# Retuned constants of the static schedule that interleaves row-max, score, value-sum and output-turn work in causal attention

A Trainium2 kernel in raw Bass, reviewed for correctness before it was run.

## The reference

~~~python
import numpy as np
import jax
import jax.numpy as jnp
def _softmax(x, axis=-1):
    return jax.nn.softmax(x, axis=axis)
def _gelu(x):
    return jax.nn.gelu(x, approximate=True)
def _silu(x):
    return jax.nn.silu(x)
def _sigmoid(x):
    return jax.nn.sigmoid(x)
def _layernorm(x, axis=-1, eps=1e-05):
    m = jnp.mean(x, axis=axis, keepdims=True)
    v = jnp.var(x, axis=axis, keepdims=True)
    return (x - m) / jnp.sqrt(v + eps)
def _scatter_add(tgt, idx, src, axis=0):
    return tgt.at[idx].add(src)
def _segment_sum(src, seg, n):
    return jax.ops.segment_sum(src, seg, n)
kernel_name = 'mk_seq_preln_d1_jaxref_r4_5abbea'
def setup_inputs(seed: int=0):
    np.random.seed(seed)
    _w = jnp.asarray
    def _L0_attn_setup():
        import jax, jax.numpy as jnp
        import numpy as np
        import math
        B, T, C = (2, 512, 256)
        H, L = (16, 64)
        DH = C // H
        DHE = DH // 2
        THETA = 10000.0
        def _rope_cache(t, dim):
            inv_freq = 1.0 / THETA ** (jnp.arange(0, dim, 2, dtype=jnp.float32) / dim)
            freqs = jnp.arange(t, dtype=jnp.float32)[:, None] * inv_freq[None, :]
            emb = jnp.concatenate((freqs, freqs), axis=-1)
            return (jnp.cos(emb), jnp.sin(emb))
        def _apply_rope(x, cos, sin):
            x1 = x[..., 0::2]
            x2 = x[..., 1::2]
            rot = jnp.stack((-x2, x1), axis=-1).reshape(x.shape)
            return x * cos[None, None] + rot * sin[None, None]
        key = jax.random.key(seed)
        ks = jax.random.split(key, 10)
        s = 0.02
        return {'x': jax.random.normal(ks[0], (B, T, C), jnp.float32), 'Wq_down': jax.random.normal(ks[1], (C, H * L), jnp.float32) * s, 'Wk_down': jax.random.normal(ks[2], (C, H * L), jnp.float32) * s, 'Wv_down': jax.random.normal(ks[3], (C, H * L), jnp.float32) * s, 'Wq_up_c': jax.random.normal(ks[4], (L, DHE), jnp.float32) * s, 'Wq_up_e': jax.random.normal(ks[5], (L, DHE), jnp.float32) * s, 'Wk_up_c': jax.random.normal(ks[6], (L, DHE), jnp.float32) * s, 'Wk_up_e': jax.random.normal(ks[7], (L, DHE), jnp.float32) * s, 'Wv_up': jax.random.normal(ks[8], (L, DH), jnp.float32) * s, 'Wc': jax.random.normal(ks[9], (C, C), jnp.float32) * s}
    _L0_attn_in = _L0_attn_setup()
    def _L0_ffn_setup():
        import jax, jax.numpy as jnp
        import numpy as np
        HIDDEN = 256
        NUM_EXPERTS = 8
        TOP_K = 2
        B, S = (4, 256)
        key = jax.random.key(seed)
        ks = jax.random.split(key, 8)
        H, E = (HIDDEN, NUM_EXPERTS)
        sc = lambda fan_in: 1.0 / np.sqrt(fan_in)
        x = jax.random.normal(ks[0], (B, S, H), dtype=jnp.float32)
        Wr = jax.random.uniform(ks[1], (H, E), minval=-sc(H), maxval=sc(H), dtype=jnp.float32)
        br = jax.random.uniform(ks[2], (E,), minval=-sc(H), maxval=sc(H), dtype=jnp.float32)
        W1 = jax.random.uniform(ks[3], (E, H, 2 * H), minval=-sc(H), maxval=sc(H), dtype=jnp.float32)
        b1 = jax.random.uniform(ks[4], (E, 2 * H), minval=-sc(H), maxval=sc(H), dtype=jnp.float32)
        W2 = jax.random.uniform(ks[5], (E, 2 * H, H), minval=-sc(2 * H), maxval=sc(2 * H), dtype=jnp.float32)
        b2 = jax.random.uniform(ks[6], (E, H), minval=-sc(2 * H), maxval=sc(2 * H), dtype=jnp.float32)
        return {'x': x, 'Wr': Wr, 'br': br, 'W1': W1, 'b1': b1, 'W2': W2, 'b2': b2}
    _L0_ffn_in = _L0_ffn_setup()
    _d = {'L0_attn_x': _L0_attn_in['x'], 'L0_attn_Wq_down': _L0_attn_in['Wq_down'], 'L0_attn_Wk_down': _L0_attn_in['Wk_down'], 'L0_attn_Wv_down': _L0_attn_in['Wv_down'], 'L0_attn_Wq_up_c': _L0_attn_in['Wq_up_c'], 'L0_attn_Wq_up_e': _L0_attn_in['Wq_up_e'], 'L0_attn_Wk_up_c': _L0_attn_in['Wk_up_c'], 'L0_attn_Wk_up_e': _L0_attn_in['Wk_up_e'], 'L0_attn_Wv_up': _L0_attn_in['Wv_up'], 'L0_attn_Wc': _L0_attn_in['Wc'], 'L0_ffn_Wr': _L0_ffn_in['Wr'], 'L0_ffn_br': _L0_ffn_in['br'], 'L0_ffn_W1': _L0_ffn_in['W1'], 'L0_ffn_b1': _L0_ffn_in['b1'], 'L0_ffn_W2': _L0_ffn_in['W2'], 'L0_ffn_b2': _L0_ffn_in['b2']}
    _x0 = _d['L0_attn_x']
    _d['L0_attn_x'] = jax.random.normal(jax.random.fold_in(jax.random.key(seed), 1), (4, 2048, 256), dtype=_x0.dtype)
    del _x0
    return _d
def reference(L0_attn_x, L0_attn_Wq_down, L0_attn_Wk_down, L0_attn_Wv_down, L0_attn_Wq_up_c, L0_attn_Wq_up_e, L0_attn_Wk_up_c, L0_attn_Wk_up_e, L0_attn_Wv_up, L0_attn_Wc, L0_ffn_Wr, L0_ffn_br, L0_ffn_W1, L0_ffn_b1, L0_ffn_W2, L0_ffn_b2):
    def _L0_attn_ref(x, Wq_down, Wk_down, Wv_down, Wq_up_c, Wq_up_e, Wk_up_c, Wk_up_e, Wv_up, Wc):
        import jax, jax.numpy as jnp
        import numpy as np
        import math
        B, T, C = (2, 512, 256)
        H, L = (16, 64)
        DH = C // H
        DHE = DH // 2
        THETA = 10000.0
        def _rope_cache(t, dim):
            inv_freq = 1.0 / THETA ** (jnp.arange(0, dim, 2, dtype=jnp.float32) / dim)
            freqs = jnp.arange(t, dtype=jnp.float32)[:, None] * inv_freq[None, :]
            emb = jnp.concatenate((freqs, freqs), axis=-1)
            return (jnp.cos(emb), jnp.sin(emb))
        def _apply_rope(x, cos, sin):
            x1 = x[..., 0::2]
            x2 = x[..., 1::2]
            rot = jnp.stack((-x2, x1), axis=-1).reshape(x.shape)
            return x * cos[None, None] + rot * sin[None, None]
        b, t, c = x.shape
        q_lat = (x @ Wq_down).reshape(b, t, H, L)
        k_lat = (x @ Wk_down).reshape(b, t, H, L)
        v_lat = (x @ Wv_down).reshape(b, t, H, L)
        q_c = jnp.einsum('bthl,ld->bhtd', q_lat, Wq_up_c)
        q_e = jnp.einsum('bthl,ld->bhtd', q_lat, Wq_up_e)
        k_c = jnp.einsum('bthl,ld->bhtd', k_lat, Wk_up_c)
        k_e = jnp.einsum('bthl,ld->bhtd', k_lat, Wk_up_e)
        v = jnp.einsum('bthl,ld->bhtd', v_lat, Wv_up)
        cos, sin = _rope_cache(t, DHE)
        q = jnp.concatenate([q_c, _apply_rope(q_e, cos, sin)], axis=-1)
        k = jnp.concatenate([k_c, _apply_rope(k_e, cos, sin)], axis=-1)
        scale = 1.0 / math.sqrt(DH)
        scores = jnp.einsum('bhqd,bhkd->bhqk', q, k) * scale
        causal = jnp.tril(jnp.ones((t, t), dtype=bool))
        scores = jnp.where(causal[None, None], scores, -jnp.inf)
        att = jax.nn.softmax(scores, axis=-1)
        y = jnp.einsum('bhqk,bhkd->bhqd', att, v)
        y = y.transpose(0, 2, 1, 3).reshape(b, t, c)
        return y @ Wc
    def _L0_ffn_ref(x, Wr, br, W1, b1, W2, b2):
        import jax, jax.numpy as jnp
        import numpy as np
        HIDDEN = 256
        NUM_EXPERTS = 8
        TOP_K = 2
        B, S = (4, 256)
        B_, S_, H = x.shape
        xf = x.reshape(-1, H)
        logits = xf @ Wr + br
        topk_w, topk_idx = jax.lax.top_k(logits, TOP_K)
        topk_w = jax.nn.softmax(topk_w, axis=-1)
        gate = jnp.sum(jax.nn.one_hot(topk_idx, NUM_EXPERTS, dtype=xf.dtype) * topk_w[..., None], axis=1)
        h = jax.nn.relu(jnp.einsum('th,ehf->etf', xf, W1) + b1[:, None, :])
        y = jnp.einsum('etf,efh->eth', h, W2) + b2[:, None, :]
        out = jnp.einsum('te,eth->th', gate, y)
        return out.reshape(B_, S_, H)
    x = L0_attn_x
    x = x + _L0_attn_ref(_layernorm(x, axis=-1), L0_attn_Wq_down, L0_attn_Wk_down, L0_attn_Wv_down, L0_attn_Wq_up_c, L0_attn_Wq_up_e, L0_attn_Wk_up_c, L0_attn_Wk_up_e, L0_attn_Wv_up, L0_attn_Wc)
    x = x + _L0_ffn_ref(_layernorm(x, axis=-1), L0_ffn_Wr, L0_ffn_br, L0_ffn_W1, L0_ffn_b1, L0_ffn_W2, L0_ffn_b2)
    return x
_drawn_inputs = setup_inputs
def setup_inputs(seed=0):
    import zlib
    import numpy as np
    out = dict(_drawn_inputs(seed))
    spreads = {}
    factors = {'L0_attn_Wq_down': 8.0,
     'L0_attn_Wk_down': 8.0,
     'L0_attn_Wv_down': 8.0,
     'L0_attn_Wq_up_c': 8.0,
     'L0_attn_Wq_up_e': 8.0,
     'L0_attn_Wk_up_c': 8.0,
     'L0_attn_Wk_up_e': 8.0,
     'L0_attn_Wv_up': 8.0,
     'L0_attn_Wc': 8.0,
     'L0_ffn_b1': 39.026,
     'L0_ffn_b2': 21.235,
     'L0_ffn_br': 8.0,
     'L0_ffn_W1': 2.785}
    for name, (base, spread) in spreads.items():
        noise = np.random.default_rng([zlib.crc32(name.encode()), seed]).standard_normal(out[name].shape)
        drawn = base * np.exp(spread * noise) if base else spread * noise
        out[name] = jnp.asarray(drawn.astype(out[name].dtype))
    for name, factor in factors.items():
        out[name] = (out[name] * factor).astype(out[name].dtype)
    return out
~~~

## The kernel before

This version passed the check below.

Parts that the change does not touch are left out, as marked.

~~~python
from contextlib import ExitStack
import math
import concourse.bass as bass
from concourse import mybir
P = 128
B, T, C = 4, 2048, 256
H, L, DH = 16, 64, 16
DHE = DH // 2
E, F = 8, 512
EPS = 1e-5
TB = 512
TILES = TB // P
CH = T // TB
NB = B * CH
QT = T // P
CC = C // P
HP = H // 2
GH = 4
HG = H // GH
NG = B * HG
VW = DH + 1
PARTS = 2
PRIMED = 1
ALU = mybir.AluOpType
ACT = mybir.ActivationFunctionType
AX = mybir.AxisListType
# ... lines 27 to 30 left out
RSQRT_MAGIC = float(0x5F3759DF)
# ... lines 32 to 57 left out
LN_STEPS = 5 + 9
# ... lines 59 to 76 left out
def project(nc, x, downs, ups, rope_cos, rope_sin, parts_dram, v_dram):
    NDOWN = 3
    with ExitStack() as ctx:
        def sb(name, shape, dt):
            return ctx.enter_context(nc.sbuf_tensor(name, shape, dt))
        def sem(name):
            return ctx.enter_context(nc.semaphore(name))
        def bank(name):
            return ctx.enter_context(nc.psum_tensor(name, [P, 512], F32))
# ... lines 86 to 144 left out
        PROJ = [(0, 0), (1, 0), (0, 1), (1, 1)]
# ... lines 146 to 167 left out
                        sp.wait_ge(plain_made, 2 * n + 2 + PRIMED)
                    if i == 2:
                        sp.wait_ge(turned_split, 2 * n + 2 + PRIMED)
                    to = parts_dram[t, :, half, :, :, bass.ds(n * TB, TB)]
                    sp.dma_start(to.rearrange("s j h n -> (j h) s n"),
                                 parts[:, u, i, :, :].bitcast(F32)).then_inc(parts_out[u], 16)
                sp.wait_ge(v_copied, 2 * n + 2 + PRIMED)
                sp.dma_start(v_dram[:, :, bass.ds(n * TILES, TILES), :, :].rearrange("a p j h d -> p a (j h d)"),
                             v_out[:, u, :, :, :, :].rearrange("p a j h d -> p a (j h d)")).then_inc(v_stored[u], 16)
            with sp.Fori(0, NB // 2 - 1) as k:
                for u in range(2):
                    sp.wait_ge(xn_made, 2 * k + u + 1)
                    load_x(2 * k + 2 + u, u)
                    store(2 * k + u, u)
            for u in range(2):
                store(NB - 2 + u, u)
            for u in range(2):
                sp.wait_ge(parts_out[u], NB // 2 * 4 * 16 + 16 * PRIMED)
                sp.wait_ge(v_stored[u], NB // 2 * 16 + 16 * PRIMED)
        @block.gpsimd
        def _(pool):
            pool.sem_inc(turned_split, PRIMED)
            nc.gpsimd.memset(up[:, :, :, :, :], 0.0).then_inc(up_clear, 1)
            nc.gpsimd.memset(up_v[:, :, :], 0.0).then_inc(up_clear, 1)
            make_identity(nc, pool, ident, ident_made)
            nc.gpsimd.memset(v_out[:, :, :, :, :, :], 1.0).then_inc(ones_set, 1)
            for table, src in ((cos, rope_cos), (sin, rope_sin)):
                pool.dma_start(table[:, :], src).then_inc(rope_in, 16)
            pool.wait_ge(rope_in, 2 * 16)
            with pool.Fori(0, B) as b:
                with pool.Fori(0, CH // 2) as c2:
                    for u in range(2):
                        n = (b * (CH // 2) + c2) * 2 + u
                        for i in range(2):
                            pool.wait_ge(swap_made, 2 * n + i + 1)
                            pool.sem_inc(pool_alone, 1)
                            nc.gpsimd.tensor_tensor(out=swapped[:, i, :], in0=swapped[:, i, :],
                                                    in1=sin[:, bass.ds((c2 * 2 + u) * TB, TB)],
                                                    op=ALU.mult).then_inc(sine_made, 1)
                        for i in range(2):
                            pool.wait_ge(part1_made, 4 * n + i + 3)
                            nc.gpsimd.tensor_tensor(out=parts[:, u, 2 + i, 1, :], in0=turned[:, i, :],
                                                    in1=parts[:, u, 2 + i, 0, :].bitcast(F32),
                                                    op=ALU.subtract).then_inc(turned_split, 1)
        @block.scalar
        def _(act):
            act.sem_inc(raw_copied, PRIMED)
            act.sem_inc(v_copied, PRIMED)
            for g in range(NDOWN * 4):
                act.wait_ge(down_turned, g + 1)
                nc.scalar.copy(down_t[:, g // 4, 2 * (g % 4):2 * (g % 4) + 2, :].rearrange("p a n -> p (a n)"),
                               ps_p[g % 4][:, :]).then_inc(down_copied, 1)
            for m in range(NDOWN):
                act.wait_ge(folded, m + 1)
                nc.scalar.copy(w_hi[:, m, :, :].rearrange("p a n -> p (a n)"), ps_p[m][:, :]).then_inc(w_hi_made, 1)
            act.wait_ge(ones_set, 1)
            def turn_rows(n, u, k):
                for a in range(CC):
                    act.wait_ge(xt_turned, CC * n + a + 1 + PRIMED)
                    nc.scalar.copy(xt_hi[:, u, a, :], ps_t[a][:, :]).then_inc(xt_hi_made, 1)
            def body(n, u, k, start_next):
                act.wait_ge(parts_out[u], k * (4 * 16) + 16 * PRIMED)
                act.wait_ge(v_stored[u], k * 16 + 16 * PRIMED)
                for i in range(2):
                    act.wait_ge(projected, 4 * n + i + 1)
                    nc.scalar.copy(parts[:, u, i, 0, :], ps_p[i][:, :]).then_inc(part1_made, 1)
                act.wait_ge(raw_read, 2 * n + PRIMED)
                for i in range(2):
                    act.wait_ge(projected, 4 * n + i + 3)
                    nc.scalar.copy(raw[:, i, :], ps_p[2 + i][:, :]).then_inc(raw_copied, 1)
                for j in range(2):
                    act.wait_ge(v_projected, 2 * n + j + 1)
                    for s in range(2):
                        last = nc.scalar.copy(
                            v_out[:, u, :, 2 * j + s, :, 0:DH],
                            ps_v[j][:, s * C:(s + 1) * C].rearrange("p (a h d) -> p a h d", a=HG, h=GH))
                    last.then_inc(v_copied, 1)
                start_next()
                for i in range(2):
                    act.wait_ge(turned_made, 2 * n + i + 1)
                    nc.scalar.copy(parts[:, u, 2 + i, 0, :], turned[:, i, :]).then_inc(part1_made, 1)
            pipeline(act, turn_rows, body)
        @block.vector
        def _(dve):
            for s in (raw_read, plain_made, xt_lo_made):
                dve.sem_inc(s, PRIMED)
            def fold_low():
                for m in range(NDOWN):
                    dve.wait_ge(w_hi_made, m + 1)
                    nc.vector.tensor_tensor(out=w_lo[:, m, :, :].rearrange("p a n -> p (a n)"), in0=ps_p[m][:, :],
                                            in1=w_hi[:, m, :, :].bitcast(F32).rearrange("p a n -> p (a n)"),
                                            op=ALU.subtract).then_inc(w_made, 1)
                dve.wait_ge(rope_in, 2 * 16)
            def normalise(n, u, k):
                steps = Steps(dve, dve_step, n * LN_STEPS)
                dve.wait_ge(x_in[u], 16 * k + 16)
                layer_norm_stats(nc, steps, xin[:, u, :, :], stats, mv, var, rstd, tmp, dve_alone)
                dve.wait_ge(xt_turned, CC * n + PRIMED)
                for j in range(TILES):
                    last = nc.vector.tensor_scalar(xn[:, u, j, :], xin[:, u, j, :], mv[:, j, 0:1],
                                                   rstd[:, j:j + 1], ALU.subtract, ALU.mult)
                last.then_inc(xn_made, 1)
                if isinstance(n, int) and n == 0:
                    fold_low()
            def body(n, u, k, start_next):
                for a in range(CC):
                    dve.wait_ge(xt_hi_made, CC * n + a + 1)
                    nc.vector.tensor_tensor(out=xt_lo[:, u, a, :], in0=ps_t[a][:, :],
                                            in1=xt_hi[:, u, a, :].bitcast(F32),
                                            op=ALU.subtract).then_inc(xt_lo_made, 1)
                start_next()
                dve.wait_ge(turned_split, 2 * n + PRIMED)
                dve.sem_inc(dve_alone, 1)
                for i in range(2):
                    dve.wait_ge(raw_copied, 2 * n + i + 1 + PRIMED)
                    dve.sem_inc(dve_alone, 1)
                    nc.vector.stream_shuffle(swapped[:, i, :], raw[:, i, :],
                                             [j ^ H for j in range(32)]).then_inc(swap_made, 1)
                    nc.vector.tensor_tensor(out=turned[:, i, :], in0=raw[:, i, :],
                                            in1=cos[:, bass.ds(n % CH * TB, TB)],
                                            op=ALU.mult).then_inc(raw_read, 1)
                for i in range(2):
                    dve.wait_ge(part1_made, 4 * n + i + 1)
                    nc.vector.tensor_tensor(out=parts[:, u, i, 1, :], in0=ps_p[i][:, :],
                                            in1=parts[:, u, i, 0, :].bitcast(F32),
                                            op=ALU.subtract).then_inc(plain_made, 1)
                for i in range(2):
                    dve.wait_ge(raw_read, 2 * n + i + 1 + PRIMED)
                    dve.wait_ge(sine_made, 2 * n + i + 1)
                    nc.vector.tensor_tensor(out=turned[:, i, :], in0=turned[:, i, :],
                                            in1=swapped[:, i, :], op=ALU.add).then_inc(turned_made, 1)
            pipeline(dve, normalise, body)
        @block.tensor
        def _(pe):
            pe.sem_inc(xt_turned, PRIMED)
            pe.wait_ge(ident_made, 2)
            pe.wait_ge(downs_in, NDOWN * 16)
            for g in range(NDOWN * 4):
                if g >= 4:
                    pe.wait_ge(down_copied, g - 3)
                for s in range(2):
                    pair = 2 * (g % 4) + s
                    for a in range(CC):
                        at = s * C + a * P
                        last = nc.tensor.transpose(ps_p[g % 4][:, at:at + P],
                                                   down[:, g // 4, a, pair * P:(pair + 1) * P], ident[:, :])
                last.then_inc(down_turned, 1)
            pe.wait_ge(down_copied, NDOWN * 4)
            pe.wait_ge(ups_in, 5 * 2 * 16)
            for m in range(NDOWN):
                for a in range(CC):
                    for pair in range(HP):
                        to = ps_p[m][:, a * C:(a + 1) * C]
                        if m < 2:
                            to = to.rearrange("p (f j h) -> p f j h", f=2, j=DHE)[:, :, :, 2 * pair:2 * pair + 2]
                        else:
                            to = to[:, pair * 2 * DH:(pair + 1) * 2 * DH]
                        last = nc.tensor.matmul(to, down_t[:, m, pair, a * P:(a + 1) * P],
                                                up[:, m, :, :, :].rearrange("p f h j -> p f j h") if m < 2 else
                                                up_v[:, :, :].rearrange("p h d -> p (h d)"),
                                                start=(a == 0 and pair == 0), stop=(a == 1 and pair == HP - 1),
                                                skip_group_check=True)
                last.then_inc(folded, 1)
            pe.wait_ge(w_made, NDOWN)
            with pe.Fori(0, NB // 2) as k:
                for u in range(2):
                    n = 2 * k + u
                    pe.wait_ge(xn_made, n + 1)
                    pe.wait_ge(xt_lo_made, CC * n + PRIMED)
                    for a in range(CC):
                        for j in range(TILES):
                            last = nc.tensor.transpose(ps_t[a][:, j * P:(j + 1) * P],
                                                       xn[:, u, j, a * P:(a + 1) * P], ident[:, :])
                        last.then_inc(xt_turned, 1)
                    pe.wait_ge(xt_lo_made, CC * n + CC + PRIMED)
                    for i, (m, half) in enumerate(PROJ):
                        pe.wait_ge(plain_made if i < 2 else raw_copied, 2 * n + PRIMED)
                        for a in range(CC):
                            cols = slice(half * P, (half + 1) * P)
                            last = three_products(nc, ps_p[i][:, :],
                                                  (w_hi[:, m, a, cols], w_lo[:, m, a, cols]),
                                                  (xt_hi[:, u, a, :], xt_lo[:, u, a, :]), a == 0, a == CC - 1)
                        last.then_inc(projected, 1)
                    pe.wait_ge(v_copied, 2 * n + PRIMED)
                    for j in range(TILES):
                        for a in range(CC):
                            cols = slice(j * P, (j + 1) * P)
                            last = three_products(nc, ps_v[j // 2][:, (j % 2) * C:(j % 2 + 1) * C],
                                                  (xt_hi[:, u, a, cols], xt_lo[:, u, a, cols]),
                                                  (w_hi[:, 2, a, :], w_lo[:, 2, a, :]),
                                                  a == 0 and j % 2 == 0, a == CC - 1)
                        if j % 2:
                            last.then_inc(v_projected, 1)
STACK = 3 * DH
ROWS = STACK + PARTS
HALF_ROWS = 64
EARLY = 12
NEG = -3.0e38
SLOTS = 2
PROBS = 6
DEEP = 4
AHEAD = 2
HOLD = {"max": -180, "scores": -300, "sum": 0, "turn_out": 0}
STEP_LIST = [(w, c, kt) for w in range(NG) for c in range(CH) for kt in range((c + 1) * TILES)]
STEP_LOW = [max(0, kt - c * TILES) * P for _, c, kt in STEP_LIST]
NSTEP = len(STEP_LIST) // NG
def score_groups():
    pieces = [(s, h) for s in range(len(STEP_LIST)) for h in range(GH)]
    groups, at = [], 0
    while at < len(pieces):
        n = 2 if len(groups) % 2 == 0 else 1
        groups.append(pieces[at:at + n])
        at += n
    return groups
def piece_width(qt, kc):
    return TB if kc < qt // TILES else (qt % TILES + 1) * P
def max_list():
    turns = [(w, late) for w in range(NG) for late in (False, True)]
    out = []
    for i, (w, late) in enumerate(turns):
        tiles = range(EARLY, QT) if late else range(EARLY)
        pieces = [("max", w, qt, pair, kc) for qt in tiles for pair in range(2) for kc in range(qt // TILES + 1)]
        turn = [("turn_max",) + turns[i - 1]] if i else []
        out += pieces[:AHEAD] + turn + pieces[AHEAD:] + [("chain", w, late)]
    return out + [("turn_max",) + turns[-1]]
def attention_plan(groups, covers):
    maxes = max_list()
    clock = 2.4
    plan, mode, issued, tile_free = [], "rows", 0.0, [0.0, 0.0]
    vector = scalar = pool = 0.0
    taken, exp_end = [0.0] * SLOTS, [0.0] * 2
    outs, exp_done, masked, rows = [], [], {}, {}
    k = s = at = 0
    copied = chain_end = 0.0
    def columns(tile, width, ready):
        nonlocal issued
        start = max(tile_free[tile], ready + 127, issued)
        tile_free[tile], issued = start + max(width / clock, 110), start
        return tile_free[tile] + 159
    while k < len(groups) or s < len(STEP_LIST) or at < len(maxes) or outs:
        if at < len(maxes) and maxes[at][0] == "chain":
            vector = chain_end = max(taken[-1] + 30, vector - 85) + 354
            plan.append(maxes[at])
            at += 1
            continue
        ready = {}
        if at < len(maxes):
            ready["max"] = max(taken[-SLOTS], chain_end if maxes[at][0] == "turn_max" else 0.0) + 53
        if k < len(groups):
            newest = groups[k][-1][0]
            w, c, _ = STEP_LIST[newest]
            placed = rows.get((w, c == CH - 1))
            if newest < s + DEEP and placed is not None:
                ready["scores"] = max(exp_end[-2] + 53, placed)
        if s < len(STEP_LIST) and k > covers[s][-1]:
            ready["sum"] = max(exp_done[covers[s][-1]] + 53, masked.get(s, 0.0) + 60,
                               copied + 53 if STEP_LIST[s][2] == 0 else 0.0)
        if outs:
            ready["turn_out"] = max(outs[0][1], taken[-SLOTS]) + 53
        def mode_of(kind):
            if kind == "turn_out" or kind == "max" and maxes[at][0] == "turn_max":
                return "whole"
            return "columns" if kind == "sum" else "rows"
        def start_of(kind):
            m = mode_of(kind)
            drained = issued if m == mode == "rows" else max(tile_free)
            return max(drained + (100 if m != mode else 0), ready[kind] + (127 if m == "rows" else 60))
        hold = dict(HOLD, turn_out=-2000 if len(outs) > 1 else HOLD["turn_out"])
        kind = min(ready, key=lambda key: start_of(key) + hold[key])
        start, m = start_of(kind), mode_of(kind)
        if m != "rows" or mode != "rows":
            tile_free[:], issued = [start, start], start
        mode = m
        if kind == "max":
            e = maxes[at]
            at += 1
            plan.append(e)
            if e[0] == "turn_max":
                tile_free[:] = [start + 60, start + 60]
                vector = max(start + 260, vector - 85) + 543
                rows[e[1:]] = vector + 6500
            else:
                w = piece_width(e[2], e[4])
                end = max(columns(0, w, ready[kind]), columns(1, w, ready[kind]))
                vector = max(end + 42, vector - 85) + (2 * w * 1.049 + 148 if e[4] < e[2] // TILES else
                                                       2 * (w * 1.045 + 152) - 83)
            taken.append(vector)
        elif kind == "scores":
            plan.append(("scores", k))
            end = max(columns(h % 2, TB - STEP_LOW[step], ready[kind]) for step, h in groups[k])
            widths = [TB - STEP_LOW[step] for step, _ in groups[k]]
            for w in widths if len(set(widths)) > 1 else [sum(widths)]:
                scalar = max(end + 42, scalar - 108) + 0.834 * w + 170
            exp_end.append(scalar)
            exp_done.append(scalar)
            for step, h in groups[k]:
                if STEP_LIST[step][2] >= STEP_LIST[step][1] * TILES and h % 2:
                    pool = masked[step] = max(scalar + 60, pool) + 408
            k += 1
        elif kind == "sum":
            plan.append(("sum", s))
            end = start + 4 * (TB - STEP_LOW[s]) / clock + 28
            tile_free[:], issued = [end, end], end
            if STEP_LOW[s] == (TILES - 1) * P:
                scalar = copied = max(end + 217, scalar - 108) + 592
                outs.append((s // NSTEP * CH + STEP_LIST[s][1], copied))
            s += 1
        else:
            plan.append(("turn_out", outs.pop(0)[0]))
            tile_free[:], issued = [start + 430, start + 430], start + 430
            vector = max(start + 630, vector - 85) + 700
            taken.append(vector)
    return plan
def attend(nc, parts_dram, v_dram, minus_dram, y_dram):
    GROUPS = score_groups()
    NPIECE = len(STEP_LIST) * GH
    COVERS = [[0] * GH for _ in STEP_LIST]
    for k, g in enumerate(GROUPS):
        for s, h in g:
            COVERS[s][h] = k
    PLAN = attention_plan(GROUPS, COVERS)
    LOADS = 13
    DIAGS = [0]
    for s, (_, c, kt) in enumerate(STEP_LIST):
        DIAGS.append(DIAGS[-1] + (2 if kt >= c * TILES else 0))
    with ExitStack() as ctx:
        def sb(name, shape, dt):
            return ctx.enter_context(nc.sbuf_tensor(name, shape, dt))
        def sem(name):
            return ctx.enter_context(nc.semaphore(name))
        q_st = sb("q_st", [P, 2, 2, T], F32R)
        k_st = sb("k_st", [P, 2, 2, T], F32R)
        v_sb = sb("v_sb", [P, 2, QT, GH, VW], F32)
        prob = sb("prob", [P, PROBS * GH, TB], F32)
        out_sb = sb("out_sb", [P, CH, TB], F32)
        y_sb = sb("y_sb", [P, 2, TILES, GH, DH], F32)
        rec = sb("rec", [P, 2, TILES, GH], F32)
        ident = sb("ident2", [P, P], F32)
        causal = sb("causal", [P, TB], F32)
        junk = sb("junk", [P, SLOTS, 2, TB], F32)
        maxes = sb("maxes", [P, GH, QT, CH], F32)
        minus = sb("minus", [P, GH * EARLY], F32)
        minus_rows = sb("minus_rows", [GH * EARLY, PARTS, P], F32R)
        ps_s = [ctx.enter_context(nc.psum_tensor(f"ps_s{i}", [P, 2 - i, 512], F32)) for i in range(2)]
        ps_m = [ctx.enter_context(nc.psum_tensor(f"ps_m{i}", [P, 2, 512], F32)) for i in range(SLOTS)]
        ps_o = ctx.enter_context(nc.psum_tensor("ps_o", [P, 512], F32))
        ident_made = sem("ident_made2")
        causal_made = sem("causal_made")
        ones_made = sem("ones_made")
        maxes_clear = sem("maxes_clear")
        banks_clear = sem("banks_clear")
        loaded = [sem(f"loaded{u}") for u in range(2)]
        scores_made = sem("scores_made")
        exp_made = sem("exp_made")
        masked = sem("masked")
        summed = sem("summed")
        out_copied = sem("out_copied")
        y_stored = [sem(f"y_stored{i}") for i in range(2)]
        rec_made = sem("rec_made")
        piece_made = sem("piece_made")
        piece_taken = sem("piece_taken")
        minus_made = sem("minus_made")
        high_made = sem("high_made")
        rows_out = sem("rows_out")
        rows_in = sem("rows_in")
        parts_v = parts_dram.rearrange("t s f j (g pr par) n -> t s f j g pr par n", pr=2, par=2)
        block = ctx.enter_context(nc.Block())
        def plan_with_ring():
            ring = 0
            for e in PLAN:
                yield e, ring
                ring += e[0] in ("max", "turn_max", "turn_out")
        def turn_number(w, late):
            return 2 * w + (1 if late else 0)
        @block.sync
        def _(sp):
            def load(g):
                b, hg, u = g // HG, g % HG, g % 2
                for i, (of_q, of_k) in enumerate(((0, 0), (0, 1), (1, 0))):
                    for par in range(2):
                        rows = slice(par * HALF_ROWS + i * DH, par * HALF_ROWS + (i + 1) * DH)
                        for to, t, of in ((q_st, 0, of_q), (k_st, 1, of_k)):
                            sp.dma_start(to[rows, u, :, :].bitcast(F32),
                                         parts_v[t, of, :, :, hg:hg + 1, :, par, b * T:(b + 1) * T].rearrange(
                                             "f j g pr n -> (f j) (g pr) n")).then_inc(loaded[u], 16)
                sp.dma_start(v_sb[:, u, :, :, :].rearrange("p k h d -> p (k h d)"),
                             v_dram[hg, :, b * QT:(b + 1) * QT, :, :].rearrange("p k h d -> p (k h d)")
                             ).then_inc(loaded[u], 16)
            def place_minus(w, late):
                lo, n = (EARLY, QT - EARLY) if late else (0, EARLY)
                sp.dma_start(minus_dram[late][:, :, :, :].rearrange("s h k n -> (h k) s n"),
                             minus_rows[0:GH * n, :, :].bitcast(F32)).then_inc(rows_out, 16)
                sp.wait_ge(rows_out, 16 * (turn_number(w, late) + 1))
                from_v = minus_dram[late].rearrange("s (pr par) k n -> s pr par (k n)", par=2)
                for par in range(2):
                    rows = slice(par * HALF_ROWS + STACK, par * HALF_ROWS + ROWS)
                    sp.dma_start(q_st[rows, w % 2, :, lo * P:(lo + n) * P].bitcast(F32),
                                 from_v[:, :, par, :]).then_inc(rows_in, 16)
            sp.wait_ge(ones_made, 2)
            load(0)
            load(1)
            for e, ring in plan_with_ring():
                if e[0] == "turn_max":
                    sp.wait_ge(piece_taken, ring + 1)
                    place_minus(e[1], e[2])
                elif e[0] == "turn_out":
                    w, c = e[1] // CH, e[1] % CH
                    sp.wait_ge(piece_taken, ring + 1)
                    to = y_dram[(w // HG) * T + c * TB:(w // HG) * T + (c + 1) * TB,
                                (w % HG) * (GH * DH):(w % HG + 1) * (GH * DH)]
                    sp.dma_start(to.rearrange("(j p) n -> p j n", p=P),
                                 y_sb[:, c % 2, :, :, :].rearrange("p j h d -> p j (h d)")
                                 ).then_inc(y_stored[c % 2], 16)
                elif e[0] == "sum" and (e[1] + 1) % NSTEP == 0 and (e[1] + 1) // NSTEP + 1 < NG:
                    sp.wait_ge(summed, e[1] + 1)
                    load((e[1] + 1) // NSTEP + 1)
# ... lines 584 to 607 left out
        def _(act):
            for e in PLAN:
                if e[0] == "scores":
                    k = e[1]
                    bank = ps_s[k % 2]
# ... lines 613 to 626 left out
                    last_exp.then_inc(exp_made, 1)
                elif e[0] == "sum" and STEP_LOW[e[1]] == (TILES - 1) * P:
                    act.wait_ge(summed, e[1] + 1)
                    nc.scalar.copy(out_sb[:, STEP_LIST[e[1]][1], :], ps_o[:, :]).then_inc(out_copied, 1)
        @block.vector
        def _(dve):
# ... lines 633 to 648 left out
            for e, ring in plan_with_ring():
# ... lines 650 to 659 left out
                elif e[0] == "turn_max":
# ... lines 661 to 668 left out
                    nc.vector.tensor_tensor(out=minus_rows[0:n, 1, :], in0=bank[0:n, 0, 0:P],
                                            in1=minus_rows[0:n, 0, :].bitcast(F32),
                                            op=ALU.subtract).then_inc(piece_taken, 1)
                elif e[0] == "turn_out":
                    c, made = e[1] % 2, e[1] // 2
                    src = ps_m[slot][:, 0, :].rearrange("p (j h d) -> p j h d", j=TILES, h=GH)
# ... lines 675 to 683 left out
        def _(pe):
# ... lines 685 to 690 left out
            for e, ring in plan_with_ring():
                slot = ring % SLOTS
                if e[0] == "scores":
                    k = e[1]
                    w, c, _ = STEP_LIST[GROUPS[k][-1][0]]
# ... lines 696 to 708 left out
                    mm.then_inc(scores_made, 1)
                elif e[0] == "sum":
                    s = e[1]
                    w, c, kt = STEP_LIST[s]
# ... lines 713 to 750 left out
WCH = 512
W_PER_LOOP = 2
TOP = 2
SLOT_TILES = TOP * B * T // P + E
CLEAR = 8
def mix(nc, x, y_dram, wc, wr, br, w1, w2, w_sb, logits, xn_dram, x1_dram, xs_dram):
    w_hi, w_lo = w_sb
    with ExitStack() as ctx:
        def sb(name, shape, dt):
            return ctx.enter_context(nc.sbuf_tensor(name, shape, dt))
        def sem(name):
            return ctx.enter_context(nc.semaphore(name))
        def bank(name):
            return ctx.enter_context(nc.psum_tensor(name, [P, 512], F32))
# ... lines 765 to 921 left out
        def _(dve):
            NSTEP = LN_STEPS
# ... lines 924 to 990 left out
def dispatch(nc, logits, tile_numbers, slots, shares, expert_of, xn_dram, xs_dram):
    NT = NB * TILES
    with ExitStack() as ctx:
        def sb(name, shape, dt=F32):
            return ctx.enter_context(nc.sbuf_tensor(name, shape, dt))
        def sem(name):
            return ctx.enter_context(nc.semaphore(name))
# ... lines 998 to 1020 left out
        ps = ctx.enter_context(nc.psum_tensor("ps_counts", [P, 512], F32))
# ... lines 1022 to 1035 left out
        SCATTERS = 16 * TOP * TILES
# ... lines 1037 to 1155 left out
def experts(nc, w_sb, expert_of, b1, b2, xs_dram, ys_dram):
    w_hi, w_lo = w_sb
    FO = F // P
    HALF = NB // 2 * W_PER_LOOP
    with ExitStack() as ctx:
        def sb(name, shape, dt=F32):
            return ctx.enter_context(nc.sbuf_tensor(name, shape, dt))
        def sem(name):
            return ctx.enter_context(nc.semaphore(name))
        def banks(name):
            return [ctx.enter_context(nc.psum_tensor(f"{name}{i}", [P, 512], F32)) for i in range(2)]
# ... lines 1167 to 1197 left out
        LAST = SLOT_TILES - 1
# ... lines 1199 to 1358 left out
def combine(nc, slots, shares, ys_dram, x1_dram, out):
    with ExitStack() as ctx:
        def sb(name, shape, dt=F32):
            return ctx.enter_context(nc.sbuf_tensor(name, shape, dt))
        def sem(name):
            return ctx.enter_context(nc.semaphore(name))
# ... lines 1365 to 1378 left out
        GATHERS = 16 * TOP * TILES
# ... lines 1380 to 1442 left out
def transformer_block(nc, w, out):
    parts_dram = nc.dram_tensor("parts_dram", (2, PARTS, 2, DHE, H, B * T), F32).ap()
    v_dram = nc.dram_tensor("v_dram", (HG, P, B * T // P, GH, VW), F32).ap()
    minus_dram = [nc.dram_tensor(f"minus_dram{late}", (PARTS, GH, n, P), F32).ap()
                  for late, n in enumerate((EARLY, QT - EARLY))]
    y_dram = nc.dram_tensor("y_dram", (B * T, C), F32).ap()
# ... lines 1449 to 1452 left out
    xn_dram, x1_dram = (nc.dram_tensor(name, (B * T, C), F32).ap() for name in ("xn_dram", "x1_dram"))
    xs_dram, ys_dram = (nc.dram_tensor(name, (SLOT_TILES * P, C), F32).ap() for name in ("xs_dram", "ys_dram"))
    with ExitStack() as ctx:
        w_sb = [ctx.enter_context(nc.sbuf_tensor(f"experts_{half}", [P, 2 * E * F * C // (P * WCH), WCH], F32R))
                for half in ("hi", "lo")]
        logits = ctx.enter_context(nc.sbuf_tensor("logits", [P, NB * TILES, E], F32))
        slots = ctx.enter_context(nc.sbuf_tensor("slots", [P, TOP, NB * TILES], I32))
        shares = [ctx.enter_context(nc.sbuf_tensor(f"shares{i}", [P, NB * TILES], F32)) for i in range(TOP)]
        expert_of = ctx.enter_context(nc.sbuf_tensor("expert_of", [P, SLOT_TILES], I32))
# ... lines 1462 to 1466 left out
_INS = ["L0_attn_x", "L0_attn_Wq_down", "L0_attn_Wk_down", "L0_attn_Wv_down", "L0_attn_Wq_up_c",
        "L0_attn_Wq_up_e", "L0_attn_Wk_up_c", "L0_attn_Wk_up_e", "L0_attn_Wv_up", "L0_attn_Wc",
        "L0_ffn_Wr", "L0_ffn_br", "L0_ffn_W1", "L0_ffn_b1", "L0_ffn_W2", "L0_ffn_b2"]
def kernel(**inputs):
# ... lines 1471 to 1480 left out
    arrays["tile_numbers"] = np.tile(np.arange(SLOT_TILES, dtype=np.float32), (P, 1))
    args = {name: nc.dram_tensor(f"in_{name}", a.shape, mybir.dt.from_np(a.dtype), kind="ExternalInput").ap()
            for name, a in arrays.items()}
    out = nc.dram_tensor("out_0", (B, T, C), F32, kind="ExternalOutput").ap()
# ... lines 1485 to 1488 left out
~~~

## The change

The attention stage is driven by a plan built in Python, and the sync, scalar, vector and tensor engines walk that plan in the same order. The change retunes the plan's cost-model preferences. Score groups may run three steps ahead of the sums instead of four, row-max pieces and scores are favoured more strongly over sums, and a lone output turn is deferred slightly. The aim is to keep the vector and scalar engines fed with less waiting on the tensor engine, without touching the arithmetic.

~~~diff
--- before.py
+++ after.py
@@ -364,11 +364,11 @@
 EARLY = 12
 NEG = -3.0e38
 SLOTS = 2
 PROBS = 6
-DEEP = 4
+DEEP = 3
 AHEAD = 2
-HOLD = {"max": -180, "scores": -300, "sum": 0, "turn_out": 0}
+HOLD = {"max": -382, "scores": -435, "sum": 0, "turn_out": 139}
 STEP_LIST = [(w, c, kt) for w in range(NG) for c in range(CH) for kt in range((c + 1) * TILES)]
 STEP_LOW = [max(0, kt - c * TILES) * P for _, c, kt in STEP_LIST]
 NSTEP = len(STEP_LIST) // NG
 def score_groups():
~~~

## The check

The check is the build for the chip, then a run in the instruction-level simulator with its race detector on. The run must end, and the outputs must be finite and agree with the reference within bounds. The ways it can end:

A. it passes
B. a data race: two accesses to the same memory (SBUF, PSUM or DRAM) that nothing orders, a PSUM bank conflict among them
C. a semaphore race: a wait that different increments can meet, or an increment or clear that is not ordered with a wait and can change what the wait sees
D. deadlock or hang: instructions wait on each other for ever, whether the build finds the cycle, the simulator stops, or the run times out
E. NaN or inf turns up in an output or on the way
F. wrong values: finite, but they differ from the reference by more than the check allows
G. a read of memory that was never written or still holds another tile's data, or an access out of bounds
H. the build refuses the kernel: no space, an operand or instruction that the hardware rules do not allow, or a check of the builder such as low-precision accumulation
I. the chip stops the program with an error

## The review, before the run

The edit changes only the order in which `attention_plan` emits entries. Instructions and the order within each kind stay the same. The hazards are therefore those where ordering rests on plan position rather than on an explicit wait.

**Plan termination.** `min(ready, ...)` must never see an empty dict. A group holds at most two pieces, so the group that completes step s has newest step at most s+1. That satisfies `newest < s + DEEP` with DEEP=3. Scores blocked by `placed is None` leave max entries to run. Safe.

**prob slots.** There are `PROBS = 6` steps of storage. Scores for step n now follow the sum of step n-3 on the tensor engine; before it was n-4. Slot n-6 is retired earlier than before. Safe.

**ps_s, ps_m, ps_o.** `ps_s[k % 2]` follows group number, and the `ps_m` slot follows the ring count that `plan_with_ring` recomputes for every plan. Neither rule depends on the constants. The eight banks are 3 + 4 + 1, unchanged.

**out_sb.** The copy `out_sb[:, STEP_LIST[e[1]][1], :]` shows only a wait on `summed`. Its safety needs turn_out(w, c) to precede the last sum of (w+1, c) on the tensor engine. `turn_out` moves from 0 to 139, so a lone output waits longer. Once `len(outs) > 1`, the hold is -2000 and beats -435 and -382. The backlog stays near two, while reuse is four outputs away. Safe.

**y_sb.** Outputs leave `outs` first in, first out, so `c, made = e[1] % 2, e[1] // 2` still counts correctly.

**minus, minus_rows, minus_dram, rows_in.** `max_list` fixes the order of chain and turn_max. Scores become ready 6.5 us after turn_max. The next turn is 32 or 48 pieces away, about 35 to 50 us of vector time.

**Loads (least trusted place).** Nothing in the planner stops max pieces of group w+2 from preceding the last sum of w. `load(w+2)` is issued only after `sp.wait_ge(summed, e[1] + 1)`. If max ran that far ahead, the tensor engine would wait for a load that depends on its own later sum. The stronger max hold pushes in this direction, so throughput needs checking.
- Vector work per head group is 48 full pieces at about 1137 ns and 32 diagonal pieces averaging about 805 ns. With turns, that is about 86 us.
- Scalar work is 24 full steps at about 1873 ns, 16 diagonal steps at about 1230 ns, and copies. That is about 67 us.
- Tensor work is about 75 us, mode switches included.

The vector engine stays the bottleneck, so scores catch up with max and then wait for rows.

Sums are not starved for long. After a full-width max at t0, a sum can start near t0+313, while the next max biased by -382 counts as about t0+755. Only the 128-wide pieces, spaced about 404 ns, shut sums out, and those are few. When `DEEP` blocks scores, only max competes, apart from an output turn if one is waiting.

Some score groups straddle a head-group boundary (pieces 160w with w mod 3 = 1). There the last sum of w-1 waits for turn_max(w, early). About 36 us of late max pieces still lie between that turn and max of w+1, against 6.5 us plus a couple of steps. `load` therefore keeps its place in the plan.

**q_st and v_sb reuse.** A load into buffer w%2 follows the last sum of w in tensor order, and all max pieces and scores of w precede that sum. Safe.

**Numerics.** The summation order over kt, the group partition and the max folds are identical. Values should not change.

Chances: A 92%, B 2%, C 1.5%, D 3%, E 0.3%, F 0.5%, G 0.4%, H 0.2%, I 0.1%.

Forecast: A.

## The result

The version deadlocked.

~~~text
DeadlockException: Deadlock detected!
simulate(): machine quiescent with 27 timeline(s) still parked — deadlock:
  core 0 I-10041: parked on SemWait { wait: SyncWait { sync_type: semaphore, id: 150, ant_name: Some("piece_made"), wait_mode: sem_ge_imm, wait_value: Some(768), wait_reg: None }, receive_overhead_ns: 7 }
  core 0 I-10042: parked on DeviceAcquire { device: Engine { engine: DVE, component: WAIT_STAGE }, role: OTHER, parts: DeviceParts { mask: 65535, mode: 0 } }
  core 0 I-10044: parked on DeviceAcquire { device: Engine { engine: DVE, component: WAIT_STAGE }, role: OTHER, parts: DeviceParts { mask: 65535, mode: 0 } }
  core 0 I-10046: parked on DeviceAcquire { device: Engine { engine: DVE, component: WAIT_STAGE }, role: OTHER, parts: DeviceParts { mask: 65535, mode: 0 } }
  core 0 I-1437: parked on SemWait { wait: SyncWait { sync_type: semaphore, id: 145, ant_name: Some("summed"), wait_mode: sem_ge_imm, wait_value: Some(320), wait_reg: None }, receive_overhead_ns: 0 }
  core 0 I-17975: parked on DeviceAcquire { device: Engine { engine: PE, component: WAIT_STAGE }, role: OTHER, parts: DeviceParts { mask: 65535, mode: 0 } }
  core 0 I-17975: parked on SemWait { wait: SyncWait { sync_type: semaphore, id: 141, ant_name: Some("loaded1"), wait_mode: sem_ge_imm, wait_value: Some(1040), wait_reg: None }, receive_overhead_ns: 29 }
  core 0 I-17976: parked on DeviceAcquire { device: Engine { engine: PE, component: WAIT_STAGE }, role: OTHER, parts: DeviceParts { mask: 65535, mode: 0 } }
  core 0 I-17978: parked on DeviceAcquire { device: Engine { engine: PE, component: WAIT_STAGE }, role: OTHER, parts: DeviceParts { mask: 65535, mode: 0 } }
  core 0 I-2213: parked on SemWait { wait: SyncWait { sync_type: semaphore, id: 143, ant_name: Some("exp_made"), wait_mode: sem_ge_imm, wait_value: Some(859), wait_reg: None }, receive_overhead_ns: 35 }
  core 0 I-2215: parked on DeviceAcquire { device: Engine { engine: Pool, component: WAIT_STAGE }, role: OTHER, parts: DeviceParts { mask: 65535, mode: 0 } }
  core 0 I-2217: parked on DeviceAcquire { device: Engine { engine: Pool, component: WAIT_STAGE }, role: OTHER, parts: DeviceParts { mask: 65535, mode: 0 } }
  core 0 I-2219: parked on DeviceAcquire { device: Engine { engine: Pool, component: WAIT_STAGE }, role: OTHER, parts: DeviceParts { mask: 65535, mode: 0 } }
  core 0 I-2221: parked on DeviceAcquire { device: Engine { engine: Pool, component: WAIT_STAGE }, role: OTHER, parts: DeviceParts { mask: 65535, mode: 0 } }
[cut]
~~~

## The repair

A later version passed the same check. Against the failing version:

~~~diff
--- before.py
+++ after.py
@@ -393,32 +393,33 @@
 def attention_plan(groups, covers):
     maxes = max_list()
     clock = 2.4
     plan, mode, issued, tile_free = [], "rows", 0.0, [0.0, 0.0]
     vector = scalar = pool = 0.0
     taken, exp_end = [0.0] * SLOTS, [0.0] * 2
     outs, exp_done, masked, rows = [], [], {}, {}
     k = s = at = 0
     copied = chain_end = 0.0
+    loaded = {0: 0.0, 1: 0.0}
     def columns(tile, width, ready):
         nonlocal issued
         start = max(tile_free[tile], ready + 127, issued)
         tile_free[tile], issued = start + max(width / clock, 110), start
         return tile_free[tile] + 159
     while k < len(groups) or s < len(STEP_LIST) or at < len(maxes) or outs:
         if at < len(maxes) and maxes[at][0] == "chain":
             vector = chain_end = max(taken[-1] + 30, vector - 85) + 354
             plan.append(maxes[at])
             at += 1
             continue
         ready = {}
-        if at < len(maxes):
-            ready["max"] = max(taken[-SLOTS], chain_end if maxes[at][0] == "turn_max" else 0.0) + 53
+        if at < len(maxes) and (maxes[at][0] == "turn_max" or maxes[at][1] in loaded):
+            ready["max"] = max(taken[-SLOTS], chain_end if maxes[at][0] == "turn_max" else loaded[maxes[at][1]]) + 53
         if k < len(groups):
             newest = groups[k][-1][0]
             w, c, _ = STEP_LIST[newest]
             placed = rows.get((w, c == CH - 1))
             if newest < s + DEEP and placed is not None:
                 ready["scores"] = max(exp_end[-2] + 53, placed)
         if s < len(STEP_LIST) and k > covers[s][-1]:
             ready["sum"] = max(exp_done[covers[s][-1]] + 53, masked.get(s, 0.0) + 60,
                                copied + 53 if STEP_LIST[s][2] == 0 else 0.0)
@@ -466,18 +467,20 @@
             k += 1
         elif kind == "sum":
             plan.append(("sum", s))
             end = start + 4 * (TB - STEP_LOW[s]) / clock + 28
             tile_free[:], issued = [end, end], end
             if STEP_LOW[s] == (TILES - 1) * P:
                 scalar = copied = max(end + 217, scalar - 108) + 592
                 outs.append((s // NSTEP * CH + STEP_LIST[s][1], copied))
             s += 1
+            if s % NSTEP == 0:
+                loaded[s // NSTEP + 1] = end + 25000
         else:
             plan.append(("turn_out", outs.pop(0)[0]))
             tile_free[:], issued = [start + 430, start + 430], start + 430
             vector = max(start + 630, vector - 85) + 700
             taken.append(vector)
     return plan
 def attend(nc, parts_dram, v_dram, minus_dram, y_dram):
     GROUPS = score_groups()
     NPIECE = len(STEP_LIST) * GH
~~~

## Which parts matter

Each of these was run through the same check:

- only the part of the repair at lines 402 to 402 (from `def columns(tile, width, ready):`) of the failing version: deadlocked, as before
- the repair without its part at lines 414 to 415 (from `if at < len(maxes):`) of the failing version: deadlocked, as before
- the repair without its part at lines 475 to 475 (from `else:`) of the failing version: was refused by the build ("ValueError: min() iterable argument is empty /   line 1486, in kernel: transformer_block(nc, args, out) /   line 1453, in transformer_block: attend(nc, parts_dram, v_dram, minus_dram, y_dram)")

## Why

**Fault.** In `attention_plan`, a max entry is offered whenever entries remain. Its readiness depends only on the slots and, for a turn, the chain: `ready["max"] = max(taken[-SLOTS], chain_end if maxes[at][0] == "turn_max" else 0.0) + 53`. Nothing ties a max piece of head group w to the load of that group. The sync engine issues `load((e[1] + 1) // NSTEP + 1)` only after `sp.wait_ge(summed, e[1] + 1)`. From group 2 on, group w therefore arrives only after the last sum of group w-2. The plan must place that sum before the first max piece of w, and only the cost model with its constants favoured that order. The change altered `HOLD` and `DEEP`, and the new plan broke that order.

**The message, counted.** `NSTEP` is 4+8+12+16 = 40. `summed` at 320 is all sums through step 319, the last of group 7, and that wait guards `load(9)`. `LOADS = 13` transfers of 16 make 208 per load. `loaded1` at 1040 is the fifth load into buffer 1 (groups 1, 3, 5, 7, 9), so it is also group 9.

The parked tensor instruction I-17975 must belong to a max piece of group 9. Sums run in order, and scores of group 9 start at step 360, too far ahead for `newest < s + DEEP`.

**Order on each queue.**
- The tensor engine reaches the max piece of group 9 first. Sum 319 stands later in its stream.
- The sync engine ignores max entries and stands at the entry for sum 319. It waits for `summed` at 320, and `load(9)` follows.

The tensor engine waits for the load, and the load waits for a sum queued behind the tensor engine's own wait. The other parked engines follow from this.
- Vector waits for `piece_made` at 768. If that wait is `ring + 1`, as the sync engine's waits on `piece_taken` are, it fits the first max of group 9: 9×80 max pieces, 17 turns and 30 output turns come before it.
- Pool waits for `exp_made` at 859. That fits group 858 (pieces 1287 and 1288), whose newest step is 322. With s = 319, `DEEP = 3` rejects it because 322 < 322 is false. Four would have admitted it.

These two readings rest on waits whose lines are left out, but they agree with each other.

**Repair.** `loaded` starts with groups 0 and 1. A max piece is offered only if `maxes[at][1] in loaded`. After a group's last sum, `loaded[s // NSTEP + 1]` is set. When s becomes 320 that is group 9, the index the sync engine loads. The required order is now part of the plan's construction, so this is a cure and not a silencing.

The runs of parts agree. The initial dictionary alone still deadlocks, and so does the repair without the gate. Without the line that adds groups, group 2 never becomes eligible, and the planner ends in the empty `min()`. The runs show that the gate and the update are needed; the initial dictionary was not left out in any run, but both other parts use its name, so the code needs it.

The `25000` only tells the cost model when the load should have landed. The membership test fixes the order, so another number should also avoid this cycle (not run). The constants in `HOLD` and `DEEP` were not touched by the shown repair.

**Not settled.** No run separates `DEEP` from the `HOLD` entries, so which of them pushed max far enough ahead is open. The earlier version had the same missing constraint and passed because its constants happened to give a good order.

## On a chip

The same program would hang on a chip, because the cycle lies in each engine's instruction order and semaphore waits and no timing can break it. This rests on the code's order; the Trainium skill's page "Debugging Trainium Hangs" lists an unsatisfiable set of semaphore waits as a cause of hangs.

## The review in hindsight

The review named the exact mechanism under "Loads (least trusted place)": "Nothing in the planner stops max pieces of group w+2 from preceding the last sum of w", followed by the tensor engine waiting on a load that needs its own later sum. It then gave D 3% and chose A.

The step that went wrong is "The vector engine stays the bottleneck, so scores catch up with max and then wait for rows." That came from average engine loads per head group and was not checked against the planner's choices. At the deadlock, all max pieces of group 8 were already placed while sum 319 of group 7 was not, so max was far ahead.

The closing line, "`load` therefore keeps its place in the plan", examined groups that straddle a boundary when w mod 3 = 1. Group 8 is not such a case. "When `DEEP` blocks scores, only max competes" was noted but not followed at s = 319, where step 322 is refused and max with a -382 bias is the rival of the missing sum.

An order needed for progress rested on heuristic constants that the diff rewrote. `attention_plan` is printed in full and is plain Python; replaying it with a check that s is at least (w-1)·40 at each max piece of group w would have shown the violation before any simulation.

## What to carry to other kernels

When a static plan fixes every engine's instruction order, list each order that progress depends on, and find the line in the planner that enforces it. An order that only cost weights make likely is open to any change of those weights, even though no instruction or semaphore changes. Do not close such a gap with average throughput; replay the planner with an assertion, or gate the entry on the event that it needs. When adding such a gate, check that every later member is admitted, since a gate without its update left the planner with no candidates.
